# Opening phase of the two-layer GNN kernel: weight load order, block-row transposition of Wv inside the Wv·Wo product, and the new placement of mask scaling, adjacency transposes and first norms

A Trainium2 kernel in Tile, reviewed for correctness before it was run.

## The reference

~~~python
import numpy as np
import jax
import jax.numpy as jnp
def _softmax(x, axis=-1):
    return jax.nn.softmax(x, axis=axis)
def _gelu(x):
    return jax.nn.gelu(x, approximate=True)
def _silu(x):
    return jax.nn.silu(x)
def _sigmoid(x):
    return jax.nn.sigmoid(x)
def _layernorm(x, axis=-1, eps=1e-5):
    m = jnp.mean(x, axis=axis, keepdims=True)
    v = jnp.var(x, axis=axis, keepdims=True)
    return (x - m) / jnp.sqrt(v + eps)
def _scatter_add(tgt, idx, src, axis=0):
    return tgt.at[idx].add(src)
def _segment_sum(src, seg, n):
    return jax.ops.segment_sum(src, seg, n)
kernel_name = 'mk_adj_preln_d2_adj_512_86c548'
def setup_inputs(seed: int = 0):
    np.random.seed(seed)
    _w = jnp.asarray
    def _rec_inputs():
        import jax
        import jax.numpy as jnp
        _gk = jax.random.key(seed)
        x = -0.0003929 + 0.9999 * jax.random.normal(jax.random.fold_in(_gk, 1), (32, 512, 512), jnp.float32)
        _w = (1.0 + jnp.arange(512, dtype=jnp.float32)) ** -0.5
        _w = _w / _w.mean()
        _pij = jnp.clip(0.0078125 * _w[:, None] * _w[None, :], 0.0, 1.0)
        _a = jax.random.uniform(jax.random.fold_in(_gk, 2), (512, 512)) < _pij
        _a = jnp.logical_or(_a, jnp.eye(512, dtype=bool))
        _af = _a.astype(jnp.float32)
        _af = _af * jax.random.uniform(jax.random.fold_in(_gk, 3), (512, 512), jnp.float32, 0.05, 1)
        adj = _af
        return x, adj
    x, adj = _rec_inputs()
    def _L0_gnn_setup():
        import jax, jax.numpy as jnp
        import numpy as np
        B, N, D, O = (8, 4096, 512, 512)
        key = jax.random.key(seed)
        k1, k2, k3, k4 = jax.random.split(key, 4)
        x = jax.random.normal(k1, (B, N, D), dtype=jnp.float32)
        adj = jax.random.uniform(k2, (N, N), dtype=jnp.float32)
        weight = jax.random.normal(k3, (D, O), dtype=jnp.float32) * 0.02
        bias = jax.random.normal(k4, (O,), dtype=jnp.float32) * 0.02
        return {'x': x, 'adj': adj, 'weight': weight, 'bias': bias}
    _L0_gnn_all = _L0_gnn_setup()
    _L0_gnn_in = {k: v for k, v in _L0_gnn_all.items() if k in ('weight', 'bias', )}
    del _L0_gnn_all
    def _L1_gnn_setup():
        import jax, jax.numpy as jnp
        import numpy as np
        B, N, D, H = (4, 2048, 512, 8)
        HD = D // H
        key = jax.random.key(seed)
        ks = jax.random.split(key, 10)
        x = jax.random.normal(ks[0], (B, N, D), dtype=jnp.float32)
        adj = (jax.random.uniform(ks[1], (N, N)) < 0.1).astype(jnp.float32)
        s = 1.0 / np.sqrt(D)
        Wq = jax.random.normal(ks[2], (D, D), dtype=jnp.float32) * s
        Wk = jax.random.normal(ks[3], (D, D), dtype=jnp.float32) * s
        Wv = jax.random.normal(ks[4], (D, D), dtype=jnp.float32) * s
        Wo = jax.random.normal(ks[5], (D, D), dtype=jnp.float32) * s
        bq = jnp.zeros((D,), jnp.float32)
        bk = jnp.zeros((D,), jnp.float32)
        bv = jnp.zeros((D,), jnp.float32)
        bo = jnp.zeros((D,), jnp.float32)
        return {'x': x, 'adj': adj, 'Wq': Wq, 'bq': bq, 'Wk': Wk, 'bk': bk, 'Wv': Wv, 'bv': bv, 'Wo': Wo, 'bo': bo}
    _L1_gnn_all = _L1_gnn_setup()
    _L1_gnn_in = {k: v for k, v in _L1_gnn_all.items() if k in ('Wq', 'bq', 'Wk', 'bk', 'Wv', 'bv', 'Wo', 'bo', )}
    del _L1_gnn_all
    return {
        "x": x,
        "adj": adj,
        "L0_gnn_weight": _L0_gnn_in["weight"],
        "L0_gnn_bias": _L0_gnn_in["bias"],
        "L1_gnn_Wq": _L1_gnn_in["Wq"],
        "L1_gnn_bq": _L1_gnn_in["bq"],
        "L1_gnn_Wk": _L1_gnn_in["Wk"],
        "L1_gnn_bk": _L1_gnn_in["bk"],
        "L1_gnn_Wv": _L1_gnn_in["Wv"],
        "L1_gnn_bv": _L1_gnn_in["bv"],
        "L1_gnn_Wo": _L1_gnn_in["Wo"],
        "L1_gnn_bo": _L1_gnn_in["bo"],
    }
def reference(x, adj, L0_gnn_weight, L0_gnn_bias, L1_gnn_Wq, L1_gnn_bq, L1_gnn_Wk, L1_gnn_bk, L1_gnn_Wv, L1_gnn_bv, L1_gnn_Wo, L1_gnn_bo):
    import jax
    import jax.numpy as jnp
    def _L0_gnn_ref(x, adj, weight, bias):
        import jax, jax.numpy as jnp
        import numpy as np
        B, N, D, O = (8, 4096, 512, 512)
        y = jnp.einsum('nm,bmd->bnd', adj, x)
        out = jnp.einsum('bnd,do->bno', y, weight) + bias
        return out
    def _L1_gnn_ref(x, adj, Wq, bq, Wk, bk, Wv, bv, Wo, bo):
        import jax, jax.numpy as jnp
        import numpy as np
        B, N, D, H = (4, 2048, 512, 8)
        HD = D // H
        b, n, d = x.shape
        q = (x @ Wq + bq).reshape(b, n, H, HD)
        k = (x @ Wk + bk).reshape(b, n, H, HD)
        v = (x @ Wv + bv).reshape(b, n, H, HD)
        scores = jnp.einsum('bqhd,bkhd->bhqk', q, k) / jnp.sqrt(jnp.float32(HD))
        scores = scores + (1.0 - adj)[None, None, :, :] * -1000000000.0
        attn = jax.nn.softmax(scores, axis=-1)
        out = jnp.einsum('bhqk,bkhd->bqhd', attn, v).reshape(b, n, d)
        return out @ Wo + bo
    h = jnp.maximum(_layernorm(x, axis=-1), 0.0)
    x = x + _L0_gnn_ref(h, adj, L0_gnn_weight, L0_gnn_bias)
    h = jnp.maximum(_layernorm(x, axis=-1), 0.0)
    x = x + _L1_gnn_ref(h, adj, L1_gnn_Wq, L1_gnn_bq, L1_gnn_Wk, L1_gnn_bk, L1_gnn_Wv, L1_gnn_bv, L1_gnn_Wo, L1_gnn_bo)
    return x
~~~

## The kernel before

This version passed the check below.

~~~python
from contextlib import ExitStack
import concourse.bass as bass
import concourse.tile as tile
from concourse import mybir
from concourse.masks import make_identity
from concourse._compat import with_exitstack
F32 = mybir.dt.float32
I32 = mybir.dt.int32
U32 = mybir.dt.uint32
AF = mybir.ActivationFunctionType
ALU = mybir.AluOpType
AX = mybir.AxisListType
PSUM = bass.MemoryType.PSUM
DRAM = bass.MemoryType.DRAM
P = 128
HD = 64
EPS = 1e-5
NEG = 1e9
ROOM = 336, 384
@with_exitstack
def gnn_two_layers(ctx: ExitStack, tc: tile.TileContext, x, adj, w0, b0, wq, bq, wk, bk, wv, bv, wo, bo, out):
    nc = tc.nc
    B, N, D = x.shape
    C = N // P
    DC = D // P
    keep = ctx.enter_context(tc.tile_pool(name="keep", bufs=1))
    def big(name):
        return keep.tile([P, C, N], F32, name=name)
    xs, hs = [big(f"x{i}") for i in range(5)], [big(f"h0_{i}") for i in range(2)]
    adjT, yT, w0_s, sel, wvo = big("adjT"), big("yT"), big("w0_s"), big("sel"), big("wvo")
    adjT_s, w0_t = (keep.tile([P, 4, 2, N // 2], F32, name=n) for n in ("adjT_s", "w0_t"))
    wv_s, wo_s = xs[3], xs[4]
    cvo = keep.tile([P, D], F32, name="cvo")
    cvo_c = keep.tile([P, DC], F32, name="cvo_c")
    b0_r = keep.tile([P, D], F32, name="b0_r")
    used = keep.tile([P, C], F32, name="used")
    before = keep.tile([P, C + 1], F32, name="before")
    idx = keep.tile([P, C, 8], U32, name="idx")
    flag = keep.tile([1, 1], I32, name="flag")
    ident = keep.tile([P, P], F32, name="ident")
    ones = keep.tile([P, P], F32, name="ones")
    mhalf = keep.tile([P, C], F32, name="mhalf")
    kept = dict(xs=xs, hs=hs, adjT=adjT, yT=yT, w0_s=w0_s, sel=sel, wv_s=wv_s, wo_s=wo_s, wvo=wvo, adjT_s=adjT_s, w0_t=w0_t,
                cvo=cvo, cvo_c=cvo_c, b0_r=b0_r, used=used, before=before, idx=idx, ident=ident, ones=ones, mhalf=mhalf)
    with ExitStack() as tmp, tc.manual_schedule():
        look = tmp.enter_context(tc.tile_pool(name="look", bufs=1))
        small = tmp.enter_context(tc.tile_pool(name="small0", bufs=4))
        ps_l = tmp.enter_context(tc.tile_pool(name="ps_l", bufs=1, space=PSUM))
        adj_s, mask = (look.tile([P, C, N], F32, name=n) for n in ("adj_s", "mask"))
        part = look.tile([P, D], F32, name="part")
        wt = [look.tile([P, DC, D], F32, name=f"wt{i}") for i in range(2)]
        bt = [look.tile([P, DC], F32, name=f"bt{i}") for i in range(2)]
        bv_c = look.tile([P, DC], F32, name="bv_c")
        wvT = yT
        def rows(w, c, n):
            return w.rearrange("(c p) o -> p c o", p=P)[:, c:c + n, :]
        for t, w in ((wv_s, wv), (wo_s, wo)):
            for c in range(DC):
                (nc.sync, nc.scalar)[c % 2].dma_start(t[:, c:c + 1, :], rows(w, c, 1))
        for t, w in ((adj_s, adj), (xs[0], x[0])):
            for c in (0, 2):
                nc.sync.dma_start(t[:, c:c + 2, :], rows(w, c, 2))
        for t, w in [(wt[0], wq), (wt[1], wk), (w0_s, w0)] + [(xs[1], x[1])] * (B > 1):
            nc.sync.dma_start(t, rows(w, 0, C))
        make_identity(nc, ident)
        nc.gpsimd.memset(ones, 1.0)
        nc.gpsimd.memset(mhalf, -0.5)
        for t, v in ((bv_c, bv), (bt[0], bq), (bt[1], bk)):
            nc.gpsimd.dma_start(t, v.rearrange("(c p) -> p c", p=P))
        first = look.tile([P, 1], F32, name="first")
        nc.scalar.activation(first, ones[:, 0:1], AF.Relu)
        def transposed(t, dst, engines):
            pts = [ps_l.tile([P, C, P], F32, name=f"pt{m}") for m in range(C)]
            for c in range(C):
                for m in range(C):
                    nc.tensor.transpose(pts[m][:, c, :], t[:, c, m * P:(m + 1) * P], ident)
                if c % 2 == 1:
                    yield
            for m in range(C):
                engines[m](dst[:, m, :], pts[m].rearrange("p c q -> p (c q)"))
            yield
        norms = [Norm(nc, small, mhalf, xs[0], hs[0], [0, 1]), Norm(nc, small, mhalf, xs[0], hs[0], [2, 3])]
        top = look.tile([P, C, 8], F32, name="top")
        def peaks(c):
            nc.vector.max(top[:, c, :], mask[:, c, :])
            nc.vector.tensor_scalar(sel[:, c, :], mask[:, c, :], top[:, c, 0:1], None, op0=ALU.is_equal)
        for _ in transposed(wv_s, wvT, (nc.scalar.copy, nc.vector.tensor_copy, nc.scalar.copy, nc.vector.tensor_copy)):
            pass
        for c in range(C):
            nc.scalar.activation(mask[:, c, :], adj_s[:, c, :], AF.Copy, bias=-1.0)
            nc.scalar.activation(mask[:, c, :], mask[:, c, :], AF.Copy, scale=NEG)
        for j in range(DC):
            if j == 0:
                nc.vector.tensor_scalar_mul(part, wo_s[:, 0, :], bv_c[:, 0:1])
            else:
                nc.vector.scalar_tensor_tensor(part, wo_s[:, j, :], bv_c[:, j:j + 1], part, op0=ALU.mult, op1=ALU.add)
        flips = transposed(adj_s, adjT, (nc.scalar.copy,) * 4)
        for i in range(DC):
            ps = ps_l.tile([P, D], F32, name="mm", bufs=2)
            for j in range(DC):
                nc.tensor.matmul(ps, wvT[:, j, i * P:(i + 1) * P], wo_s[:, j, :], start=(j == 0), stop=(j == DC - 1))
            if i == 0:
                next(flips)
                peaks(0)
                peaks(1)
            if i == 1:
                next(flips)
                for n in (0, 1):
                    norms[0].stats(n)
                norms[0].power()
                for v, r in ((b0, b0_r), (bo, cvo)):
                    nc.gpsimd.dma_start(r, bass.AP(tensor=v.tensor, offset=v.offset, ap=[[0, P], [1, D]]))
                norms[1].stats(0)
                norms[0].offset()
                norms[1].stats(1)
                norms[1].power()
            nc.scalar.copy(wvo[:, i, :].rearrange("p (c q e) -> p q c e", q=4, c=4),
                           ps.rearrange("p (q c e) -> p q c e", q=4, c=4))
            if i == 1:
                next(flips)
                norms[0].relu(0)
                norms[0].relu(1)
                peaks(2)
                norms[1].offset()
                peaks(3)
            if i == 2:
                norms[1].relu(0)
                norms[1].relu(1)
        both = look.tile([P, N], F32, name="both")
        nc.vector.tensor_add(both, sel[:, 0, :], sel[:, 1, :])
        for c in range(2, C):
            nc.vector.tensor_add(both, both, sel[:, c, :])
        gap = look.tile([P, C], F32, name="gap")
        nc.vector.tensor_sub(gap, top[:, :, 0], top[:, :, 1])
        least = look.tile([P, 1], F32, name="least")
        nc.vector.tensor_reduce(least, gap, AX.X, ALU.min)
        for i in range(4):
            sum_b(nc, adjT_s, adjT, i)
        sums = look.tile([P, 4], F32, name="sums")
        few = ps_l.tile([P, 4, C], F32, name="few")
        many = ps_l.tile([P, 4, C], F32, name="many")
        count, need, sure = (look.tile([P, 1], F32, name=n) for n in ("count", "need", "sure"))
        def squares(i):
            nc.scalar.activation(bt[i], bt[i], AF.Square, accum_out=sums[:, 2 * i + 1:2 * i + 2])
            nc.scalar.activation(wt[i], wt[i], AF.Square, accum_out=sums[:, 2 * i:2 * i + 1])
        def decide():
            nc.vector.tensor_reduce(count, many[:, 0, :], AX.X, ALU.add)
            fits = look.tile([P, 1], F32, name="fits")
            nc.vector.tensor_scalar(fits, count, float(ROOM[0]), None, op0=ALU.is_le)
            nc.vector.tensor_scalar(count, count, float(ROOM[1]), fits, op0=ALU.is_le, op1=ALU.add)
            nc.vector.tensor_reduce(need, many[:, 1, :], AX.X, ALU.add)
            nc.vector.tensor_scalar(need, need, 130.0, 1000.0, op0=ALU.mult, op1=ALU.add)
            nc.vector.tensor_tensor(sure, least, need, ALU.is_gt)
            nc.vector.tensor_mul(sure, sure, count)
        for d in range(DC):
            ps = ps_l.tile([P, N], F32, name="mm", bufs=2)
            for m in range(C):
                if d == 2 and m == 1:
                    nc.tensor.matmul(many[:, 0, :], ones, used, start=True, stop=True)
                    nc.tensor.matmul(many[:, 1, :], ones, sums, start=True, stop=True)
                if d == 3 and m == 2:
                    nc.tensor.matmul(few[0:1, 1, 0:1], sure, ones[:, 0:1], start=True, stop=True)
                if d == 3 and m == 0:
                    bias = ps_l.tile([P, D], F32, name="pt0")
                    nc.tensor.matmul(bias, ones, part, start=True, stop=True)
                nc.tensor.matmul(ps, hs[0][:, m, d * P:(d + 1) * P], adjT[:, m, :], start=(m == 0), stop=(m == C - 1))
            if d == 0:
                squares(0)
            nc.scalar.copy(yT[:, d, :], ps)
            if d == 0:
                squares(1)
                for m in range(C):
                    nc.tensor.matmul(few[:, 0, m:m + 1], both[:, m * P:(m + 1) * P], ones[:, 0:1], start=True, stop=True)
                if B > 1:
                    norms.append(Norm(nc, small, mhalf, xs[1], hs[1], range(C)))
                    norms[2].stats(0)
                nc.vector.tensor_scalar_min(used, few[:, 0, :], 1.0)
                if B > 1:
                    for c in range(1, C):
                        norms[2].stats(c)
                    norms[2].power()
                for i in range(2):
                    sum_b(nc, w0_t, w0_s, i)
                if B > 1:
                    norms[2].offset()
            if d == 2:
                decide()
                nc.vector.memset(before[:, 0:1], 0.0)
                for m in range(1, C + 1):
                    nc.vector.tensor_add(before[:, m:m + 1], before[:, m - 1:m], many[:, 0, m - 1:m])
                for c in (0, 1):
                    nc.vector.max_index(idx[:, c, :], top[:, c, :], mask[:, c, :])
        nc.vector.tensor_copy(flag, few[0:1, 1, 0:1])
        for c in (2, 3):
            nc.vector.max_index(idx[:, c, :], top[:, c, :], mask[:, c, :])
        nc.vector.tensor_add(cvo, bias, cvo)
        nc.vector.tensor_mul(part.rearrange("p (c q e) -> p c q e", q=4, c=4),
                             cvo.rearrange("p (q c e) -> p c q e", q=4, c=4),
                             ident.rearrange("p (q e) -> p q e", q=4).unsqueeze(1).broadcast_to([P, 4, 4, 32]))
        nc.vector.tensor_reduce(cvo_c, part.rearrange("p (c n) -> p c n", c=DC), AX.X, ALU.add)
        if B > 1:
            for c in range(C):
                norms[2].relu(c)
        for c in range(C):
            nc.vector.tensor_add(xs[0][:, c, :], xs[0][:, c, :], b0_r)
    single = nc.values_load(flag[0:1, 0:1])
    with tc.If(single > 2 * P - 1) as cmp:
        single_path(tc, x, wv, bv, wo, bo, out, kept, ROOM[0])
    with cmp.Else():
        with tc.If(single > P - 1) as cmp2:
            single_path(tc, x, wv, bv, wo, bo, out, kept, ROOM[1])
        with cmp2.Else():
            general_path(tc, x, adj, wq, bq, wk, bk, wv, bv, wo, bo, out, kept)
def blk(t, chunks, cols, half=256):
    return t[:, 2 * chunks:2 * chunks + 2, cols * half:(cols + 1) * half]
def sum_b(nc, s, t, i, half=256):
    b11, b12, b21, b22 = blk(t, 0, 0, half), blk(t, 0, 1, half), blk(t, 1, 0, half), blk(t, 1, 1, half)
    if i == 0:
        nc.vector.tensor_sub(s[:, 0], b12, b11)
    elif i == 1:
        nc.vector.tensor_sub(s[:, 1], b22, s[:, 0])
    elif i == 2:
        nc.vector.tensor_sub(s[:, 2], b22, b12)
    else:
        nc.vector.tensor_sub(s[:, 3], b21, s[:, 1])
class Norm:
    def __init__(self, nc, small, mhalf, src, dst, chunks):
        self.nc, self.small, self.mhalf = nc, small, mhalf
        self.src, self.dst, self.chunks = src, dst, chunks
        n = len(chunks)
        self.mv = small.tile([P, n, nc.vector.BN_AGGR_DIM], F32, name="mv")
        self.rstd = small.tile([P, n], F32, name="rstd")
        self.off = small.tile([P, n], F32, name="off")
    def stats(self, i):
        st = self.small.tile([P, self.nc.vector.BN_STATS_DIM], F32, name="st")
        self.nc.vector.bn_stats(st, self.src[:, self.chunks[i], :])
        self.nc.vector.bn_aggr(self.mv[:, i, :], st)
    def power(self):
        n = len(self.chunks)
        ve = self.small.tile([P, n], F32, name="ve")
        self.nc.vector.tensor_scalar_add(ve, self.mv[:, :, 1], EPS)
        self.nc.gpsimd.tensor_tensor(self.rstd, ve, self.mhalf[:, 0:n], ALU.pow)
    def offset(self):
        self.nc.vector.scalar_tensor_tensor(self.off, self.mv[:, :, 0], -1.0, self.rstd, op0=ALU.mult, op1=ALU.mult)
    def relu(self, i, blocks=False):
        c = self.chunks[i]
        dst, src = self.dst[:, c, :], self.src[:, c, :]
        if blocks:
            dst = dst.rearrange("p (q c e) -> p c q e", q=4, c=4)
            src = src.rearrange("p (c q e) -> p c q e", q=4, c=4)
        self.nc.scalar.activation(dst, src, AF.Relu,
                                  bias=self.off[:, i:i + 1], scale=self.rstd[:, i:i + 1])
@with_exitstack
def single_path(ctx: ExitStack, tc: tile.TileContext, x, wv, bv, wo, bo, out, kept, room):
    nc = tc.nc
    B, N, D = x.shape
    C, DC = N // P, D // P
    HALF, WIDE = N // 2, room // 2
    S = (room + 31) // 32
    xs, hs, adjT, yT, w0_s, sel, wvo, adjT_s, w0_t, cvo, cvo_c, b0_r, used, before, idx, ident, ones, mhalf = (
        kept[k] for k in ("xs", "hs", "adjT", "yT", "w0_s", "sel", "wvo", "adjT_s", "w0_t", "cvo", "cvo_c", "b0_r", "used",
                          "before", "idx", "ident", "ones", "mhalf"))
    consts = ctx.enter_context(tc.tile_pool(name="consts", bufs=1))
    work = ctx.enter_context(tc.tile_pool(name="work", bufs=1))
    small = ctx.enter_context(tc.tile_pool(name="small", bufs=4))
    ps_m = ctx.enter_context(tc.tile_pool(name="ps_m", bufs=6, space=PSUM))
    ps_t = ctx.enter_context(tc.tile_pool(name="ps_t", bufs=2, space=PSUM))
    dram = ctx.enter_context(tc.tile_pool(name="dram", bufs=3, space=DRAM))
    X, H0 = {0: xs[0], 1: xs[1]}, {0: hs[0], 1: hs[1]}
    PUT, H0S, H1, HS, HC, HT, HTS, Z, ZT, ZR = {}, {}, {}, {}, {}, {}, {}, {}, {}, {}
    def load_x(b):
        X[b] = xs[b % 5]
        for c in range(C):
            nc.sync.dma_start(X[b][:, c, :], x[b, c * P:(c + 1) * P, :])
    def sum_a(s, t, i):
        a11, a12, a21, a22 = blk(t, 0, 0), blk(t, 1, 0), blk(t, 0, 1), blk(t, 1, 1)
        if i == 0:
            nc.vector.tensor_add(s[:, 0], a21, a22)
        elif i == 1:
            nc.vector.tensor_sub(s[:, 1], s[:, 0], a11)
        elif i == 2:
            nc.vector.tensor_sub(s[:, 2], a11, a21)
        else:
            nc.vector.tensor_sub(s[:, 3], a12, s[:, 1])
    def product(a, sa, bt, sb, take, half=HALF):
        def gemm(bank, lhs, rhs, first):
            for m in range(2):
                for k in range(2):
                    nc.tensor.matmul(bank[:, m, 0:half], lhs[:, k, m * P:(m + 1) * P], rhs[:, k, :],
                                     start=(first and m == 0 and k == 0), stop=(k == 1), skip_group_check=True)
        u, v, w = None, None, None
        for piece in ("p1", "p5", "u2", "c11", "c22", "c12", "c21"):
            if piece == "p1":
                u = bank = ps_m.tile([P, 2, HALF], F32, name="mm")
                gemm(u, blk(a, 0, 0), blk(bt, 0, 0, half), True)
            elif piece == "p5":
                v = bank = ps_m.tile([P, 2, HALF], F32, name="mm")
                gemm(v, sa[:, 0], sb[:, 0], True)
            elif piece == "u2":
                bank = u
                gemm(u, sa[:, 1], sb[:, 1], False)
            elif piece == "c11":
                w = bank = ps_m.tile([P, 2, HALF], F32, name="mm")
                gemm(w, blk(a, 1, 0), blk(bt, 1, 0, half), True)
            elif piece == "c22":
                bank = u
                gemm(u, sa[:, 2], sb[:, 2], False)
            elif piece == "c12":
                bank = v
                gemm(v, sa[:, 3], blk(bt, 1, 1, half), False)
            else:
                bank = u
                gemm(u, blk(a, 1, 1), sb[:, 3], False)
            meanwhile = yield
            for f in meanwhile or ():
                f()
            take(piece, bank[:, :, 0:half])
    PLACE = {"p1": (0, 0), "p5": (1, 1), "u2": (0, 1), "c11": (0, 0), "c22": (1, 1), "c12": (0, 1), "c21": (1, 0)}
    def take_new(t):
        def take(piece, bank):
            dst = blk(t, *PLACE[piece])
            if piece in ("c11", "c22", "c12"):
                nc.vector.tensor_add(dst, bank, dst)
            else:
                nc.scalar.copy(dst, bank)
        return take
    def take_z(t):
        def take(piece, bank):
            i, k = PLACE[piece]
            dst = blk(t, i, k, WIDE)
            if piece in ("c11", "c22", "c12"):
                nc.vector.tensor_add(dst, bank, dst)
            else:
                for m in range(2):
                    nc.scalar.activation(dst[:, m, :], bank[:, m, :], AF.Identity,
                                         bias=cvo_c[:, 2 * i + m:2 * i + m + 1])
        return take
    def take_onto(t):
        def take(piece, bank):
            dst = blk(t, *PLACE[piece])
            nc.vector.tensor_add(dst, bank, dst)
        return take
    wvo_t = consts.tile([P, 4, 2, HALF], F32, name="wvo_t")
    dest = consts.tile([P, C], I32, name="dest")
    place = consts.tile([P, C], I32, name="place")
    pos = consts.tile([P, C], F32, name="pos")
    yTs = sel.rearrange("p c (a n) -> p c a n", a=2)
    num = ctx.enter_context(tc.tile_pool(name="num", bufs=1))
    upper = num.tile([P, P], F32, name="upper")
    other = num.tile([P, C], F32, name="other")
    gap = num.tile([P, 1], F32, name="gap")
    def number_rows():
        counts = ps_t.tile([P, DC, P], F32, name="pt")
        nc.tensor.matmul(counts[:, 1, 0:C], upper, used, start=True, stop=True)
        nc.tensor.matmul(counts[:, 2, 0:1], upper, ones[:, 0:1], start=True, stop=True)
        nc.vector.tensor_add(pos, counts[:, 1, 0:C], before[:, 0:C])
        for m in range(C):
            nc.vector.tensor_scalar(other[:, m:m + 1], counts[:, 2, 0:1], float(m * P), before[:, C:C + 1],
                                    op0=ALU.add, op1=ALU.add)
        nc.vector.tensor_sub(other, other, pos)
        nc.vector.tensor_sub(pos, pos, other)
        nc.vector.tensor_mul(pos, pos, used)
        nc.vector.tensor_add(pos, pos, other)
        nc.vector.tensor_copy(dest, pos)
    def places():
        table = dram.tile([N, 1], I32, name="table", bufs=1)
        nc.sync.dma_start(table.rearrange("(c p) o -> p (c o)", p=P), dest)
        return table
    def look_up(table):
        for c in range(C):
            nc.gpsimd.indirect_dma_start(
                out=place[:, c:c + 1], out_offset=None, in_=table,
                in_offset=bass.IndirectOffsetOnAxis(ap=idx[:, c, 0:1], axis=0))
    def norm(src, dst, chunks):
        return Norm(nc, small, mhalf, src, dst, chunks)
    def ln0(b):
        H0[b] = hs[b % 2]
        return norm(X[b], H0[b], range(C))
    def add_b0(b, c):
        nc.vector.tensor_add(X[b][:, c, :], X[b][:, c, :], b0_r)
    def h0_sum(b, i):
        if i == 0:
            H0S[b] = work.tile([P, 4, 2, HALF], F32, name="h0s")
        sum_a(H0S[b], H0[b], i)
    def yT_sum(b, i):
        sum_a(yTs, yT, i)
    def aggregate(b):
        return product(H0[b], H0S[b], adjT, adjT_s, take_new(yT))
    def layer0(b):
        return product(yT, yTs, w0_s, w0_t, take_onto(X[b]))
    def layer0_rows(b):
        for c in range(C):
            bank = ps_m.tile([P, D], F32, name="mm")
            for d in range(DC):
                nc.tensor.matmul(bank, yT[:, d, c * P:(c + 1) * P], w0_s[:, d, :], start=(d == 0), stop=(d == DC - 1))
            for f in (yield) or ():
                f()
            nc.vector.tensor_add(X[b][:, c, :], bank, X[b][:, c, :])
    def put_h(b, c):
        if c == 0:
            HS[b] = dram.tile([N, D], F32, name="hs")
        if b == B - 1:
            nc.sync.dma_start(HS[b].rearrange("(c p) d -> p c d", p=P)[:, c:c + 2, :], H1[b][:, c:c + 2, :])
            return
        for i in range(c, c + 2):
            stored = nc.gpsimd.indirect_dma_start(
                out=HS[b], out_offset=bass.IndirectOffsetOnAxis(ap=dest[:, i:i + 1], axis=0),
                in_=H1[b][:, i, :], in_offset=None)
            nc.gpsimd.memset(gap, 0.0)
            for other_rows in PUT.setdefault(b, []):
                tc.declare_no_dep(stored.ins, other_rows.ins, reason="other rows")
            PUT[b].append(stored)
    def get_h(b):
        HC[b] = work.tile([P, S, P], F32, name="hc")
        rows = HS[b].rearrange("(s j) (q f) -> q j s f", j=32, q=4)
        for q in range(4):
            load = nc.sync.dma_start(HC[b][32 * q:32 * q + 32, :, :], rows[q][:, 0:S, :])
            for stored in PUT[b]:
                tc.add_manual_dep(load.ins, stored.ins.name, mybir.DependencyInfo(
                    mybir.DependencyClass.Sync, mybir.DependencyReason.DATA), reason="all rows")
    def get_all(b):
        for c in range(C):
            nc.gpsimd.indirect_dma_start(
                out=hs[0][:, c, :], out_offset=None, in_=HS[b],
                in_offset=bass.IndirectOffsetOnAxis(ap=idx[:, c, 0:1], axis=0))
    def transpose_all(r):
        pt = ps_t.tile([P, DC, P], F32, name="pt")
        for d in range(DC):
            nc.tensor.transpose(pt[:, d, :], hs[0][:, r, d * P:(d + 1) * P], ident)
        nc.scalar.copy(hs[1][:, :, r * P:(r + 1) * P], pt)
    def add_cvo(b, c):
        nc.vector.tensor_add(X[b][:, c, :], X[b][:, c, :], cvo)
    def layer1_rows(b):
        for r in range(C):
            bank = ps_m.tile([P, D], F32, name="mm")
            for d in range(DC):
                if d == 2 and r + 1 < C:
                    transpose_all(r + 1)
                nc.tensor.matmul(bank, hs[1][:, d, r * P:(r + 1) * P], wvo[:, d, :], start=(d == 0), stop=(d == DC - 1))
            x_r = X[b][:, r, :].rearrange("p (q c e) -> p q c e", q=4, c=4)
            nc.vector.tensor_add(x_r, bank.rearrange("p (c q e) -> p q c e", q=4, c=4), x_r)
            nc.sync.dma_start(out[b, r * P:(r + 1) * P, :], X[b][:, r, :])
            for i in range(2):
                add_z(B - 3 + r // 2, 2 * (r % 2) + i, nc.sync if r < 2 else nc.scalar)
    def transpose_h(b, r):
        if r == 0:
            HT[b] = adjT[:, :, 0:32 * S] if b == B - 2 else work.tile([P, DC, 32 * S], F32, name="hT")
        s0, s1 = 4 * r, min(4 * r + 4, S)
        nc.vector.transpose(HT[b][:, :, 32 * s0:32 * s1].rearrange("p c (s j) -> p s c j", j=32),
                            HC[b][:, s0:s1, :].rearrange("p s (c e) -> p s c e", c=4))
    def hT_sum(b, i):
        if i == 0:
            HTS[b] = adjT_s[:, :, :, 0:WIDE] if b == B - 2 else work.tile([P, 4, 2, WIDE], F32, name="hTs")
        sum_b(nc, HTS[b], HT[b], i, WIDE)
    def layer1(b):
        ZT[b] = work.tile([P, DC, 32 * S], F32, name="h0s" if b == B - 2 else "zs")
        if room < 32 * S:
            nc.gpsimd.memset(ZT[b][:, :, room:32 * S], 0.0)
        return product(wvo, wvo_t, HT[b], HTS[b], take_z(ZT[b]), WIDE)
    def put_z(b, s0, s1):
        if b not in Z:
            Z[b] = dram.tile([32 * S, D], F32, name="z")
            ZR[b] = work.tile([P, S, P], F32, name="hc" if b == B - 2 else "zr")
        nc.vector.transpose(ZR[b][:, s0:s1, :].rearrange("p s (c e) -> p s c e", c=4),
                            ZT[b][:, :, 32 * s0:32 * s1].rearrange("p c (s j) -> p s c j", j=32))
        rows = Z[b].rearrange("(s j) (q f) -> q j s f", j=32, q=4)
        for q in range(4):
            eng = nc.scalar if q > 1 and (b, s0) in ((B - 3, 6), (B - 2, 0)) else nc.sync
            eng.dma_start(rows[q][:, s0:s1, :], ZR[b][32 * q:32 * q + 32, s0:s1, :])
    def finish(b):
        for c in range(C):
            nc.gpsimd.indirect_dma_start(
                out=X[b][:, c, :], out_offset=None, in_=Z[b],
                in_offset=bass.IndirectOffsetOnAxis(ap=place[:, c:c + 1], axis=0), compute_op=ALU.add)
    late_z = {B - 3: sel, B - 2: yT}
    def fetch(b):
        for c in range(C):
            nc.gpsimd.indirect_dma_start(
                out=late_z[b][:, c, :], out_offset=None, in_=Z[b],
                in_offset=bass.IndirectOffsetOnAxis(ap=place[:, c:c + 1], axis=0))
    def add_z(b, c, eng):
        nc.vector.tensor_add(X[b][:, c, :], late_z[b][:, c, :], X[b][:, c, :])
        eng.dma_start(out[b, c * P:(c + 1) * P, :], X[b][:, c, :])
    def store(b):
        for c in range(C):
            nc.sync.dma_start(out[b, c * P:(c + 1) * P, :], X[b][:, c, :])
    def run(steps, work_by_step):
        if steps is None:
            for todo in work_by_step:
                for f in todo:
                    f()
            return
        next(steps)
        for todo in work_by_step:
            try:
                steps.send(todo)
            except StopIteration:
                return
    with tc.manual_schedule():
        nc.gpsimd.affine_select(out=upper, in_=ones, compare_op=ALU.is_ge, fill=0.0, base=-1,
                                pattern=[[1, P]], channel_multiplier=-1)
        for b in range(B + 1):
            todo = [[] for _ in range(21)]
            def put(batch, step, f, *args):
                if 0 <= batch < B:
                    todo[step].append(lambda: f(batch, *args))
            put(b - 2, 15 if b == B - 1 else 1, fetch if b > B - 2 else finish)
            if b < 2:
                put(b + 2, 2 * b, load_x)
            if b > 0:
                put(b + 3, 15, load_x)
            for i, step in enumerate((0, 1, 2, 3) if b != 1 else (1, 2, 3, 4)):
                put(b + 1, step, h0_sum, i)
            put(b - 2, 14 if b == B - 1 else 0, put_z, 0, 6)
            if b == B - 1:
                put(b - 2, 13, put_z, 6, S)
            for r, step in enumerate((10, 11, 12) if b in (1, B - 1) else (5, 7, 8) if b < B else ()):
                put(b - 1, step, transpose_h, r)
            for c, step in enumerate((1, 3, 9, 12) if b == 0 else (9, 10, 11, 12) if b == B - 2 else (14, 15, 17, 19)):
                put(b + 1, step, add_b0, c)
            if b < B:
                H1[b] = work.tile([P, C, D], F32, name="h1")
                halves = [norm(X[b], H1[b], [0, 1]), norm(X[b], H1[b], [2, 3])]
            put(b, 6 if b > 0 else 2, lambda b: halves[0].stats(0))
            put(b, 6 if b > 0 else 2, lambda b: halves[0].stats(1))
            put(b, 6 if b > 0 else 2, lambda b: halves[0].power())
            put(b, 7 if b > 0 else 3, lambda b: halves[1].stats(0))
            put(b, 7 if b > 0 else 3, lambda b: halves[0].offset())
            put(b, 8 if b > 0 else 7, lambda b: halves[0].relu(0, b < B - 1))
            put(b, 8 if b > 0 else 7, lambda b: halves[1].stats(1))
            put(b, 8 if b > 0 else 7, lambda b: halves[1].power())
            put(b, 9 if b > 0 else 7, lambda b: halves[0].relu(1, b < B - 1))
            put(b, 9, put_h, 0)
            put(b, 9 if b > 0 else 8, lambda b: halves[1].offset())
            put(b, 10 if b > 0 else 9, lambda b: halves[1].relu(0, b < B - 1))
            put(b, 10, lambda b: halves[1].relu(1, b < B - 1))
            put(b, 11, put_h, 2)
            if b < B - 1:
                put(b - 2, 12, store)
            if b < B - 1:
                put(b, 16, get_h)
            else:
                put(b, 13, get_all)
                for c in range(C):
                    put(b, 15 + c, add_cvo, c)
            for i, step in enumerate((12, 13, 13, 14) if b in (1, B - 1) else (11, 11, 12, 12) if b < B else ()):
                put(b - 1, step, hT_sum, i)
            for i, step in enumerate((13, 13, 13, 14) if b in (0, B - 2) else (14, 15, 16, 18)):
                put(b + 1, step, yT_sum, i)
            if b < B and b != B - 2:
                put(b - 1, 20, put_z, 6, S)
            ahead = []
            put(b + 2, 8, lambda b: ahead.append(ln0(b)))
            for c, step in enumerate((9, 10, 13, 13) if b > 0 else (8, 9, 10, 11)):
                put(b + 2, step, lambda b, c: ahead[0].stats(c), c)
            put(b + 2, 14 if b > 0 else 11, lambda b: ahead[0].power())
            put(b + 2, 17 if b > 0 else 12, lambda b: ahead[0].offset())
            for c, step in enumerate((17, 18, 19, 20) if b > 0 else (12, 13, 14, 14)):
                put(b + 2, step, lambda b, c: ahead[0].relu(c), c)
            if b == 0:
                put(0, 1, lambda b: number_rows())
                for i in (2, 3):
                    put(0, 12, lambda b, i: sum_b(nc, w0_t, w0_s, i), i)
                todo[3] += todo[4] + todo[5] + todo[6]
                run(layer0_rows(0), todo[0:4])
            if b == B - 1:
                put(b, 18, lambda b: transpose_all(0))
            if b == 1:
                tables = []
                put(1, 0, lambda b: tables.append(places()))
                put(1, 16, lambda b: look_up(tables[0]))
                for i, step in enumerate((5, 5, 6, 6)):
                    put(1, step, lambda b, i: sum_a(wvo_t, wvo, i), i)
            if 0 < b < B:
                run(layer0(b), todo[0:7])
            elif b == B:
                run(None, todo[0:7])
            run(aggregate(b + 1) if b + 1 < B else layer1(b - 2) if b < B else None, todo[7:14])
            run(layer1(b - 1) if 0 < b < B and b != B - 2 else None, todo[14:21])
        layer1_rows(B - 1)
@with_exitstack
def general_path(ctx: ExitStack, tc: tile.TileContext, x, adj, wq, bq, wk, bk, wv, bv, wo, bo, out, kept):
    nc = tc.nc
    B, N, D = x.shape
    H = D // HD
    C = N // P
    DC = D // P
    assert N == 512 and D == 512 and DC == H // 2
    xs, hs, adjT, yT, w0_s, mask, wv_s, wo_s, h1s, b0_r, ident = (
        kept[k] for k in ("xs", "hs", "adjT", "yT", "w0_s", "sel", "wv_s", "wo_s", "wvo", "b0_r", "ident"))
    consts = ctx.enter_context(tc.tile_pool(name="consts", bufs=1))
    work = ctx.enter_context(tc.tile_pool(name="work", bufs=2))
    small = ctx.enter_context(tc.tile_pool(name="small", bufs=5))
    ps_s = ctx.enter_context(tc.tile_pool(name="ps_s", bufs=4, space=PSUM))
    ps_t = ctx.enter_context(tc.tile_pool(name="ps_t", bufs=2, space=PSUM))
    ps_m = ctx.enter_context(tc.tile_pool(name="ps_m", bufs=2, space=PSUM))
    X = {}
    def load_x(b):
        X[b] = xs[b % 3]
        for c in range(C):
            nc.sync.dma_start(X[b][:, c, :], x[b, c * P:(c + 1) * P, :])
    def load_w(w, name):
        t = kept[name].rearrange("p a b n -> p a (b n)")
        nc.sync.dma_start(t, w.rearrange("(c p) o -> p c o", p=P))
        return t
    def load_row(v, name):
        t = consts.tile([P, D], F32, name=name)
        nc.gpsimd.dma_start(t, bass.AP(tensor=v.tensor, offset=v.offset, ap=[[0, P], [1, D]]))
        return t
    def load_col(v, name):
        t = consts.tile([P, DC], F32, name=name)
        nc.gpsimd.dma_start(t, v.rearrange("(c p) -> p c", p=P))
        return t
    load_x(0)
    nc.scalar.dma_start(mask, adj.rearrange("(c p) m -> p c m", p=P))
    wq_s, bq_c = load_w(wq, "adjT_s"), load_col(bq, "bq_c")
    wk_s, bk_c = load_w(wk, "w0_t"), load_col(bk, "bk_c")
    bv_r, bo_r = load_row(bv, "bv_r"), load_row(bo, "bo_r")
    mhalf = consts.tile([P, 1], F32, name="mhalf")
    nc.gpsimd.memset(mhalf, -0.5)
    for c in range(C):
        nc.vector.tensor_scalar(mask[:, c, :], mask[:, c, :], 1.0, NEG, op0=ALU.subtract, op1=ALU.mult)
    def norm_relu(src, dst):
        st = small.tile([P, nc.vector.BN_STATS_DIM], F32, name="st")
        nc.vector.bn_stats(st, src)
        mv = small.tile([P, nc.vector.BN_AGGR_DIM], F32, name="mv")
        nc.vector.bn_aggr(mv, st)
        ve = small.tile([P, 1], F32, name="ve")
        nc.vector.tensor_scalar_add(ve, mv[:, 1:2], EPS)
        rstd = small.tile([P, 1], F32, name="rstd")
        nc.gpsimd.tensor_tensor(rstd, ve, mhalf, ALU.pow)
        nc.vector.tensor_scalar(dst, src, mv[:, 0:1], 0.0, op0=ALU.subtract, op1=ALU.max)
        nc.scalar.activation(dst, dst, AF.Copy, scale=rstd)
    H0, YT, H1, H1T, Q, K, V, OT = {}, {}, {}, {}, {}, {}, {}, {}
    def ln0(b, c):
        if c == 0:
            H0[b] = hs[0]
        norm_relu(X[b][:, c, :], H0[b][:, c, :])
        nc.gpsimd.tensor_add(X[b][:, c, :], X[b][:, c, :], b0_r)
    def aggregate(b, d):
        if d == 0:
            YT[b] = hs[1]
        ps = ps_m.tile([P, N], F32, name="mm")
        for m in range(C):
            nc.tensor.matmul(ps, H0[b][:, m, d * P:(d + 1) * P], adjT[:, m, :], start=(m == 0), stop=(m == C - 1))
        nc.scalar.copy(YT[b][:, d, :], ps)
    def layer0(b, c):
        ps = ps_m.tile([P, D], F32, name="mm")
        for d in range(DC):
            nc.tensor.matmul(ps, YT[b][:, d, c * P:(c + 1) * P], w0_s[:, d, :], start=(d == 0), stop=(d == DC - 1))
        nc.vector.tensor_add(X[b][:, c, :], ps, X[b][:, c, :])
        H1[b, c] = h1s[:, c, :]
        norm_relu(X[b][:, c, :], H1[b, c])
        nc.gpsimd.tensor_add(X[b][:, c, :], X[b][:, c, :], bo_r)
    def transpose_h(b, c):
        if c == 0:
            H1T[b] = hs[1]
        pt = ps_t.tile([P, DC, P], F32, name="pt")
        for d in range(DC):
            nc.tensor.transpose(pt[:, d, :], H1[b, c][:, d * P:(d + 1) * P], ident)
        nc.vector.tensor_copy(H1T[b][:, :, c * P:(c + 1) * P], pt)
    def query(b, o):
        if o == 0:
            Q[b] = work.tile([P, DC, N], F32, name="q")
        ps = ps_m.tile([P, N], F32, name="mm")
        for d in range(DC):
            nc.tensor.matmul(ps, wq_s[:, d, o * P:(o + 1) * P], H1T[b][:, d, :], start=(d == 0), stop=(d == DC - 1))
        nc.vector.tensor_scalar(Q[b][:, o, :], ps, bq_c[:, o:o + 1], HD ** -0.5, op0=ALU.add, op1=ALU.mult)
    def key(b, o):
        if o == 0:
            K[b] = work.tile([P, DC, N], F32, name="k")
        ps = ps_m.tile([P, N], F32, name="mm")
        for d in range(DC):
            nc.tensor.matmul(ps, wk_s[:, d, o * P:(o + 1) * P], H1T[b][:, d, :], start=(d == 0), stop=(d == DC - 1))
        nc.scalar.activation(K[b][:, o, :], ps, AF.Identity, bias=bk_c[:, o:o + 1])
    def value(b, c):
        if c == 0:
            V[b] = work.tile([P, C, D], F32, name="v")
        ps = ps_m.tile([P, D], F32, name="mm")
        for d in range(DC):
            nc.tensor.matmul(ps, H1T[b][:, d, c * P:(c + 1) * P], wv_s[:, d, :], start=(d == 0), stop=(d == DC - 1))
        nc.vector.tensor_add(V[b][:, c, :], ps, bv_r)
    E, PT = {}, {}
    STEPS = C * H // 4
    TILES = [(0, 0), (0, 1), (1, 0), (1, 1)]
    def where(g):
        b, r = divmod(g, STEPS)
        p, r = divmod(r, C // 2)
        return b, p, 2 * r
    def scores(g):
        b, p, c0 = where(g)
        tiles = []
        for dc, s in TILES:
            c, rows = c0 + dc, slice(s * HD, (s + 1) * HD)
            ps = ps_s.tile([P, N], F32, name="s")
            nc.tensor.matmul(ps, Q[b][rows, p, c * P:(c + 1) * P], K[b][rows, p, :], start=True, stop=True)
            tiles.append(ps)
        for (dc, s), ps in zip(TILES, tiles):
            e = work.tile([P, N], F32, name="e", bufs=7)
            nc.vector.tensor_add(e, ps, mask[:, c0 + dc, :])
            nmax = small.tile([P, 1], F32, name="nmax")
            nc.vector.tensor_reduce(nmax, e, AX.X, ALU.max, negate=True)
            rs = small.tile([P, 1], F32, name="rs")
            nc.scalar.activation(e, e, AF.Exp, bias=nmax, accum_out=rs)
            ri = small.tile([P, 1], F32, name="ri")
            nc.vector.reciprocal(ri, rs)
            nc.vector.tensor_scalar_mul(e, e, ri)
            E[g, dc, s] = e
    def transpose_p(g, dc, s):
        b, p, c0 = where(g)
        c = c0 + dc
        if c == 0:
            PT[b, p, s] = work.tile([P, C, N], F32, name="pT", bufs=2)
        e = E.pop((g, dc, s))
        pt = ps_t.tile([P, C, P], F32, name="pt")
        for k in range(C):
            nc.tensor.transpose(pt[:, k, :], e[:, k * P:(k + 1) * P], ident)
        nc.scalar.copy(PT[b, p, s][:, :, c * P:(c + 1) * P], pt)
    def attend(b, p):
        if p == 0:
            OT[b] = yT
        ps = ps_m.tile([P, N], F32, name="mm")
        for k in range(C):
            for s in range(2):
                h = 2 * p + s
                nc.tensor.matmul(ps[s * HD:(s + 1) * HD, :], V[b][:, k, h * HD:(h + 1) * HD], PT[b, p, s][:, k, :],
                                 start=(k == 0), stop=(k == C - 1))
        nc.scalar.copy(OT[b][:, p, :], ps)
    def project(b, c):
        ps = ps_m.tile([P, D], F32, name="mm")
        for d in range(DC):
            nc.tensor.matmul(ps, OT[b][:, d, c * P:(c + 1) * P], wo_s[:, d, :], start=(d == 0), stop=(d == DC - 1))
        nc.vector.tensor_add(X[b][:, c, :], ps, X[b][:, c, :])
        nc.sync.dma_start(out[b, c * P:(c + 1) * P, :], X[b][:, c, :])
    plan = {}
    def at(first, piece, ahead, n=4):
        for i in range(n):
            plan.setdefault(divmod(first + i, 4), []).append((piece, ahead, i))
    at(0, aggregate, 1)
    at(4, project, -1)
    at(8, lambda b, i: load_x(b), 2, n=1)
    at(8, layer0, 1)
    at(14, transpose_h, 1)
    at(18, query, 1)
    at(22, key, 1)
    at(26, value, 1)
    at(20, ln0, 2)
    for c in range(C):
        ln0(0, c)
    if B > 1:
        load_x(1)
    for piece in (aggregate, layer0, transpose_h, query, key, value):
        for i in range(4):
            piece(0, i)
    if B > 1:
        for c in range(C):
            ln0(1, c)
    for g in range(B * STEPS + STEPS):
        b, r = divmod(g, STEPS)
        if b < B:
            scores(g)
        for slot, tile_ in enumerate(TILES):
            done = g - 1
            if 0 <= done < B * STEPS:
                transpose_p(done, *tile_)
            for piece, ahead, i in plan.get((r, slot), ()):
                if (b < B and 0 <= b + ahead < B) or (b == B and ahead == -1):
                    piece(b + ahead, i)
        done = g - 1
        if 0 <= done < B * STEPS and done % (C // 2) == C // 2 - 1:
            attend(*where(done)[:2])
_INS = ["x", "adj", "L0_gnn_weight", "L0_gnn_bias", "L1_gnn_Wq", "L1_gnn_bq", "L1_gnn_Wk", "L1_gnn_bk",
        "L1_gnn_Wv", "L1_gnn_bv", "L1_gnn_Wo", "L1_gnn_bo"]
_OUTS = [((32, 512, 512), "float32")]
def kernel(**inputs):
    import numpy as _np
    import concourse.bacc as _bacc
    import concourse.tile as _tile
    from concourse import mybir as _mybir
    from concourse.bass_utils import run_bass_kernel_spmd as _run
    nc = _bacc.Bacc("TRN2", target_bir_lowering=False, num_devices=1)
    arrays, args = {}, []
    for name in _INS:
        a = _np.ascontiguousarray(inputs[name])
        arrays[f"in_{name}_dram"] = a
        args.append(nc.dram_tensor(f"in_{name}_dram", a.shape, _mybir.dt.from_np(a.dtype), kind="ExternalInput").ap())
    for i, (shape, dtype) in enumerate(_OUTS):
        dt = _mybir.dt.from_np(_np.dtype(dtype))
        args.append(nc.dram_tensor(f"out_{i}_dram", shape, dt, kind="ExternalOutput").ap())
    with _tile.TileContext(nc) as tc:
        gnn_two_layers(tc, *args)
    r = _run(nc, [arrays], core_ids=[0])
    got = tuple(r.results[0][f"out_{i}_dram"] for i in range(len(_OUTS)))
    return got[0]
~~~

## The change

The change aims to start the Wv·Wo product sooner. It loads the first block row of Wv, then all of Wo, then the rest of Wv, and it transposes Wv one block row at a time between the product's own matmuls instead of all at once beforehand. Mask scaling, the bias product, the adjacency transposes and the first layer norms move to later trips of the same loop, so that the scalar and vector engines do not delay the evacuation of the first products.

~~~diff
--- before.py
+++ after.py
@@ -53,11 +53,11 @@
         bv_c = look.tile([P, DC], F32, name="bv_c")
         wvT = yT
         def rows(w, c, n):
             return w.rearrange("(c p) o -> p c o", p=P)[:, c:c + n, :]
-        for t, w in ((wv_s, wv), (wo_s, wo)):
-            for c in range(DC):
-                (nc.sync, nc.scalar)[c % 2].dma_start(t[:, c:c + 1, :], rows(w, c, 1))
+        for i, (t, w, c) in enumerate([(wv_s, wv, 0)] + [(wo_s, wo, c) for c in range(DC)] +
+                                      [(wv_s, wv, c) for c in range(1, DC)]):
+            (nc.sync, nc.scalar)[i % 2].dma_start(t[:, c:c + 1, :], rows(w, c, 1))
         for t, w in ((adj_s, adj), (xs[0], x[0])):
             for c in (0, 2):
                 nc.sync.dma_start(t[:, c:c + 2, :], rows(w, c, 2))
         for t, w in [(wt[0], wq), (wt[1], wk), (w0_s, w0)] + [(xs[1], x[1])] * (B > 1):
@@ -68,43 +68,53 @@
         for t, v in ((bv_c, bv), (bt[0], bq), (bt[1], bk)):
             nc.gpsimd.dma_start(t, v.rearrange("(c p) -> p c", p=P))
         first = look.tile([P, 1], F32, name="first")
         nc.scalar.activation(first, ones[:, 0:1], AF.Relu)
-        def transposed(t, dst, engines):
+        def transposed(t, dst):
             pts = [ps_l.tile([P, C, P], F32, name=f"pt{m}") for m in range(C)]
             for c in range(C):
                 for m in range(C):
                     nc.tensor.transpose(pts[m][:, c, :], t[:, c, m * P:(m + 1) * P], ident)
                 if c % 2 == 1:
                     yield
             for m in range(C):
-                engines[m](dst[:, m, :], pts[m].rearrange("p c q -> p (c q)"))
+                nc.scalar.copy(dst[:, m, :], pts[m].rearrange("p c q -> p (c q)"))
             yield
+        def turn(i):
+            pt = ps_l.tile([P, C, P], F32, name=f"pt{i}")
+            for j in range(DC):
+                nc.tensor.transpose(pt[:, j, :], wv_s[:, i, j * P:(j + 1) * P], ident)
+            (nc.scalar.copy, nc.scalar.copy, nc.vector.tensor_copy, nc.vector.tensor_copy)[i](
+                wvT[:, :, i * P:(i + 1) * P], pt)
+        def scale(c):
+            nc.scalar.activation(mask[:, c, :], adj_s[:, c, :], AF.Copy, bias=-1.0)
+            nc.scalar.activation(mask[:, c, :], mask[:, c, :], AF.Copy, scale=NEG)
         norms = [Norm(nc, small, mhalf, xs[0], hs[0], [0, 1]), Norm(nc, small, mhalf, xs[0], hs[0], [2, 3])]
         top = look.tile([P, C, 8], F32, name="top")
         def peaks(c):
             nc.vector.max(top[:, c, :], mask[:, c, :])
             nc.vector.tensor_scalar(sel[:, c, :], mask[:, c, :], top[:, c, 0:1], None, op0=ALU.is_equal)
-        for _ in transposed(wv_s, wvT, (nc.scalar.copy, nc.vector.tensor_copy, nc.scalar.copy, nc.vector.tensor_copy)):
-            pass
-        for c in range(C):
-            nc.scalar.activation(mask[:, c, :], adj_s[:, c, :], AF.Copy, bias=-1.0)
-            nc.scalar.activation(mask[:, c, :], mask[:, c, :], AF.Copy, scale=NEG)
-        for j in range(DC):
+        def bias_part(j):
             if j == 0:
                 nc.vector.tensor_scalar_mul(part, wo_s[:, 0, :], bv_c[:, 0:1])
             else:
                 nc.vector.scalar_tensor_tensor(part, wo_s[:, j, :], bv_c[:, j:j + 1], part, op0=ALU.mult, op1=ALU.add)
-        flips = transposed(adj_s, adjT, (nc.scalar.copy,) * 4)
+        flips = transposed(adj_s, adjT)
+        turn(0)
         for i in range(DC):
             ps = ps_l.tile([P, D], F32, name="mm", bufs=2)
             for j in range(DC):
+                if (i, j) in ((0, 2), (1, 0), (1, 2)):
+                    turn(1 + i + j // 2 * i)
                 nc.tensor.matmul(ps, wvT[:, j, i * P:(i + 1) * P], wo_s[:, j, :], start=(j == 0), stop=(j == DC - 1))
             if i == 0:
+                for j in range(DC):
+                    bias_part(j)
+            if i == 1:
                 next(flips)
                 peaks(0)
                 peaks(1)
-            if i == 1:
+            if i == 2:
                 next(flips)
                 for n in (0, 1):
                     norms[0].stats(n)
                 norms[0].power()
@@ -115,16 +125,18 @@
                 norms[1].stats(1)
                 norms[1].power()
             nc.scalar.copy(wvo[:, i, :].rearrange("p (c q e) -> p q c e", q=4, c=4),
                            ps.rearrange("p (q c e) -> p q c e", q=4, c=4))
-            if i == 1:
+            if i < 2:
+                scale(2 * i)
+                scale(2 * i + 1)
+            if i == 2:
                 next(flips)
                 norms[0].relu(0)
                 norms[0].relu(1)
                 peaks(2)
                 norms[1].offset()
                 peaks(3)
-            if i == 2:
                 norms[1].relu(0)
                 norms[1].relu(1)
         both = look.tile([P, N], F32, name="both")
         nc.vector.tensor_add(both, sel[:, 0, :], sel[:, 1, :])
~~~

## The check

The check is the build for the chip, then a run in the instruction-level simulator with its race detector on. The run must end, and the outputs must be finite and agree with the reference within bounds. The ways it can end:

A. it passes
B. a data race: two accesses to the same memory (SBUF, PSUM or DRAM) that nothing orders, a PSUM bank conflict among them
C. a semaphore race: a wait that different increments can meet, or an increment or clear that is not ordered with a wait and can change what the wait sees
D. deadlock or hang: instructions wait on each other for ever, whether the build finds the cycle, the simulator stops, or the run times out
E. NaN or inf turns up in an output or on the way
F. wrong values: finite, but they differ from the reference by more than the check allows
G. a read of memory that was never written or still holds another tile's data, or an access out of bounds
H. the build refuses the kernel: no space, an operand or instruction that the hardware rules do not allow, or a check of the builder such as low-precision accumulation
I. the chip stops the program with an error

## The review, before the run

**Layout of the Wv transpose.** The old code put the transpose of `t[:, c, m*P:(m+1)*P]` in `pts[m][:, c, :]` and copied it to `dst[:, m, :]`. So `wvT[p, m, c*P+q]` was `wv[c*P+q, m*P+p]`. The new `turn(i)` transposes `wv_s[:, i, j*P:(j+1)*P]` into `pt[:, j, :]` and copies to `wvT[:, :, i*P:(i+1)*P]`, which gives the same array. Both sides of the copy are [128, 4, 128].

**Which turn runs when.** This index expression deserves the least trust: `turn(1 + i + j // 2 * i)`.
- (0,2) gives 1+0+0 = 1.
- (1,0) gives 1+1+0 = 2.
- (1,2) gives 1+1+1 = 3.

With `turn(0)` before the loop, each block row is turned once. Row i is read only by `wvT[:, j, i * P:(i + 1) * P]` on trip i. Row 1 is ready in trip 0, and rows 2 and 3 in trip 1, so nothing is read before it is written.

**PSUM.** `ps_l` still has pt0 to pt3, two `mm`, `few` and `many`, which makes eight banks.
- Each `turn` uses its own pt tag once.
- `transposed` is a generator, so the adjacency pts are created at the first `next(flips)`. That call is now in trip 1, after `turn(3)`. Their first writes wait for four copies already issued on ScalarE and VectorE.
- `mm` on trip 2 waits for the `wvo` copy of trip 0, which is earlier in the ScalarE order.
- Every wait points to earlier code, so there is no cycle over slots or between in-order engines.

**Transposes inside an open accumulation group.** `turn` runs between `start` and `stop` of `ps`, but in other banks. The Trainium skill's PSUM page limits a first-matmul clear to the output's own 2 KiB bank, so the partial sum in `mm` survives. `transpose_all(r + 1)` inside `layer1_rows` already has this form.

**Generator steps.** `flips` needs three calls: chunks 0–1, chunks 2–3, then the copies. They fall in trip 1, trip 2 before the `wvo` copy, and trip 2 after it. `adjT` is complete before `sum_b(nc, adjT_s, adjT, i)`.

**Mask.** `scale(0)` and `scale(1)` run at the end of trip 0, and `peaks(0)` and `peaks(1)` in trip 1. `scale(2)` and `scale(3)` end trip 1, and `peaks(2)` and `peaks(3)` are in trip 2. All `sel` chunks exist before `both`.

**Norms.** In trip 2, each half's stats and power precede its offset, and its relu calls come last. All four chunks of `hs[0]` are written before the aggregate matmuls. `small` has four buffers, and the counts per tag do not change.

**Bias.** `bias_part(0)` writes `part` before the later parts accumulate onto it. `cvo` is still loaded from `bo` before `tensor_add(cvo, bias, cvo)`.

**DMAs.** Eight weight loads still alternate between sync and scalar, as before. The list covers wv 0, wo 0–3 and wv 1–3, each chunk once. Each consumer depends on the tile region it reads.

**Shared storage.** `wvT` is `yT`, which is overwritten only after the loop by `nc.scalar.copy(yT[:, d, :], ps)`. That is a tracked write after read. ScalarE writes columns 0–255 of each `wvT` row block and VectorE writes 256–511, so the bytes are disjoint. The copies of blocks 2 and 3 do not touch block 1, which the PE reads in trip 1. `xs[3]` and `xs[4]` are reloaded only inside the branch.

**Numerics and names.** The sums keep their order and dtype. No other caller passes the removed `engines` argument. The new helper names shadow nothing that is used later.

What remains is a tracking or builder detail around the finer interleaving, and no line shows one.

A 0.94, B 0.015, C 0.005, D 0.015, E 0.003, F 0.01, G 0.005, H 0.005, I 0.002

Forecast: A

## The result

The version passed the check.

## An earlier try

An earlier version of this change deadlocked:

~~~text
DeadlockException: Deadlock detected!
Tile pt3_196 (needed by I-197, InstMatmult from kernel.py::85) is waiting for a slot of tag 'pt3' (without tag= or offset=, a tile's tag is its name) of pool 'ps_l' (bufs=1); all of that tag's slots are held by pt3_175.
If the tiles on a line above must be live at the same time, raise bufs= for their tag or give some of them another tag.
  line 802, in kernel: with _tile.TileContext(nc) as tc:
~~~

From that version to this one:

~~~diff
--- before.py
+++ after.py
@@ -103,8 +103,8 @@
         for i in range(DC):
             ps = ps_l.tile([P, D], F32, name="mm", bufs=2)
             for j in range(DC):
-                if j == 2 and i + 1 < DC:
-                    turn(i + 1)
+                if (i, j) in ((0, 2), (1, 0), (1, 2)):
+                    turn(1 + i + j // 2 * i)
                 nc.tensor.matmul(ps, wvT[:, j, i * P:(i + 1) * P], wo_s[:, j, :], start=(j == 0), stop=(j == DC - 1))
             if i == 0:
                 for j in range(DC):
~~~

## Which parts matter

Each of these was run through the same check:

- the change without its part at lines 57 to 59 (from `for t, w in ((wv_s, wv), (wo_s, wo)):`) of the kernel before: passed the check

## Why

**The slot order of pt0 to pt3 decides this change, and the earlier try shows it.** The pool `ps_l` has one buffer for each pt name. `turn(i)` uses one of the names and `transposed(adj_s, adjT)` uses all four. The adjacency tiles are first written at the first `next(flips)`, after the matmuls of trip 1. They are fully read only by `nc.scalar.copy(dst[:, m, :], ...)` at the third `next(flips)`, late in trip 2.

In the earlier try the condition was `if j == 2 and i + 1 < DC:` with `turn(i + 1)`. That puts `turn(1)` in trip 0, `turn(2)` in trip 1 and `turn(3)` in trip 2.

In code order the adjacency tile for pt3 comes first, after the matmuls of trip 1. The tile of `turn(3)` comes second, before the j = 2 matmul of trip 2. The message agrees: pt3_175 holds the slot and the later pt3_196 waits for it. Its "kernel.py::85", counted from the diff headers, is the transpose inside `turn`.

The holder still needed its chunk 2 and 3 transposes, from the second `next(flips)`, and its copy, from the third. All of those stand after the waiting transpose in code, and the transposes are on the same engine as the waiter. The waiter therefore blocked the work that would have released it.

The present version takes the same row one trip earlier. `if (i, j) in ((0, 2), (1, 0), (1, 2)):` yields rows 1, 2 and 3, so `turn(3)` runs before the j = 2 matmul of trip 1, ahead of the first `next(flips)`. The holder of pt3 is now `turn(3)`, and the waiter is the adjacency tile. The holder's release is the `nc.vector.tensor_copy` at the end of `turn(3)`, already issued. The wait points backwards and ends.

**Rows of wvT.** Trip i reads only columns `i * P:(i + 1) * P`. Row 1 is copied in trip 0, and rows 2 and 3 in trip 1, so each row is written before its trip. A `turn` placed after its trip's reads would have made the product read unwritten columns (not run).

**Open accumulation group.** The transposes of `turn(1)` and `turn(3)` fall between the first and last matmul into `ps`; those of `turn(0)` and `turn(2)` come before a group opens. Each pt tile is 4 × 128 fp32, one full 2 KiB bank, and `mm` has its own banks. By the Trainium skill's PSUM page, a starting matmul clears status bits only in the bank of its own output, and the transposes write other banks, so the partial sum stays.

**Mask and peaks.** `scale(0)` and `scale(1)` end trip 0, before `peaks(0)` and `peaks(1)` in trip 1. `scale(2)` and `scale(3)` end trip 1, before the other two peaks in trip 2. For chunks 0 and 1, one trip less of lead would have let `nc.vector.max` read mask chunks not yet written (not run).

**Load order.** The version that kept the old weight loads also passed. The new DMA order is therefore not needed for correctness; each matmul or transpose depends on the tile it reads.

The runs do not test the moved mask scaling, bias product or norms separately. For these the argument rests on the code order and on the two passing runs, which both contain them.

## On a chip

The pass does not show whether the earlier start of the product saves time on a chip. The Trainium skill's DMA page says DMAs issued from different engines share the same 16 DMA engines, so alternating sync and scalar queues adds no bandwidth. Nothing shown measures the new order on hardware.

## The review in hindsight

The forecast was right. The deciding step was evaluating `turn(1 + i + j // 2 * i)` for all three pairs and then placing the generator's first step "in trip 1, after `turn(3)`". Those two facts together make every pt slot wait point to copies already issued, which is exactly what the earlier try lacked: its `turn(3)` came after that first step.

The review also read the uneven condition `(i, j) in ((0, 2), (1, 0), (1, 2))` as an index to verify and checked each row against the trip that reads it. One sentence is loose: it puts `turn` between `start` and `stop` of `ps`, but `turn(2)` at (1, 0) runs before that trip's group opens; the conclusion about the partial sum is unaffected. It could have added why `turn(3)` may not slide in among the matmuls of trip 2, since that is the limit the odd schedule respects.

## What to carry to other kernels

When two producers share single-buffered PSUM tags and one is a generator advanced in steps, list the first write and last read of every tile in code order. Where the second producer's first write stands before the last access of the first producer's tile, check whether that access, or work it depends on, is queued behind the waiting write; here it was, and the build found a deadlock. When transposes are interleaved into a loop of products, evaluate the index expression for every trip. Check both that each row precedes its reader and that its slot is free at that point.
